# A change to a kernel

A Trainium2 kernel in raw Bass. Each change is traced through the code before it is run; then its result is given, and at the end why.

## The inputs

From the reference program:

~~~python
kernel_name = 'mk_gnn_preln_d2_gnn_r8_0325d6'
~~~

The reference program's inputs, by name, type and shape:

~~~text
x: float32 [6250, 256]
src: int32 [100000]
dst: int32 [100000]
edge_type_2: int32 [100000]
edge_weight: float32 [100000]
L0_gnn_gat_W: float32 [256, 256]
L0_gnn_att_src: float32 [4, 64]
L0_gnn_att_dst: float32 [4, 64]
L0_gnn_gat_bias: float32 [256]
L0_gnn_prelu1_a: float32 [256]
L0_gnn_Wq: float32 [256, 256]
L0_gnn_bq: float32 [256]
L0_gnn_Wk: float32 [256, 256]
L0_gnn_bk: float32 [256]
L0_gnn_Wv: float32 [256, 256]
L0_gnn_bv: float32 [256]
L0_gnn_Wskip: float32 [256, 256]
L0_gnn_bskip: float32 [256]
L0_gnn_prelu2_a: float32 [256]
L1_gnn_W_src: float32 [256, 256]
L1_gnn_W_dst: float32 [256, 256]
L1_gnn_att_src: float32 [2, 8, 32]
L1_gnn_att_dst: float32 [2, 8, 32]
L1_gnn_bias: float32 [256]
L1_gnn_ln1_g: float32 [256]
L1_gnn_ln1_b: float32 [256]
L1_gnn_ln2_g: float32 [256]
L1_gnn_ln2_b: float32 [256]
L1_gnn_ffn_W1: float32 [1024, 256]
L1_gnn_ffn_b1: float32 [1024]
L1_gnn_ffn_W2: float32 [256, 1024]
L1_gnn_ffn_b2: float32 [256]
~~~

## The kernel

This version passes the check below. Parts that the changes do not touch are left out, as marked.

~~~python
import concourse.bass as bass
from concourse import mybir
from contextlib import ExitStack
F32 = mybir.dt.float32
I32 = mybir.dt.int32
BF16 = mybir.dt.bfloat16
ALU = mybir.AluOpType
ACT = mybir.ActivationFunctionType
DVE_ENGINE = mybir.EngineType.DVE
PE_ENGINE = mybir.EngineType.PE
ACT_ENGINE = mybir.EngineType.Activation
P = 128
N = 6250
E = 100000
D = 256
NB = (N + P - 1) // P
# ... lines 17 to 21 left out
G = 16
HALF = G // 2
VISITS = NT + NB - 1
NBATCH = (VISITS + G - 1) // G
assert NBATCH % 2 == 0
VC = (NBATCH * G + P - 1) // P
NV = VC * P
HB = 8
# ... lines 30 to 33 left out
YR = 2 * G
# ... lines 35 to 46 left out
WA = D + 2 * H2
# ... lines 48 to 71 left out
    else:
        eng.reg_mov(reg, value)
        eng.wait_ge(sem, 1)
        eng.wait_ge(sem, reg)
def spread(ap, n):
    return ap.unsqueeze(2).to_broadcast([ap.shape[0], ap.shape[1], n])
def constants(nc, m):
    with ExitStack() as ctx:
        S = Sems(nc, ctx, "const")
        block = ctx.enter_context(nc.Block())
        @block.gpsimd
        def _(pool):
            nc.gpsimd.iota(m.iota[:, :], [[1, P]], base=0, channel_multiplier=0,
                           allow_small_or_imprecise_dtypes=True).then_inc(S["iota"], 1)
            nc.gpsimd.iota(m.pcol[:, :], [[0, 1]], base=0, channel_multiplier=1,
                           allow_small_or_imprecise_dtypes=True).then_inc(S["iota"], 1)
            nc.gpsimd.iota(m.ints[:, :], [[-G, HB]], base=0, channel_multiplier=1).then_inc(S["iota"], 1)
        @block.vector
        def _(dve):
            c = Chain(dve, S["dve"])
            nc.vector.memset(m.half[:, :], -0.5)
            nc.vector.memset(m.ones[:, :], 1.0)
            nc.vector.memset(m.ends[:, :], 0.0)
            nc.vector.memset(m.joined[:, :], 0.0)
            nc.vector.memset(m.joins[:, :, :], 0.0)
            nc.vector.memset(m.runs[:, :], -BIG)
            dve.wait_ge(S["iota"], 3)
            nc.vector.tensor_scalar(m.first_row[:, :], m.ints[:, :], 0, None, ALU.is_equal)
            c.step(nc.vector.tensor_scalar(m.ident[:, :], m.iota[:, :], m.pcol[:, 0:1], None, ALU.is_equal))
            nc.vector.tensor_copy(m.ident16[:, :], m.ident[:, :])
class Phase:
    def __init__(self, m, name, heads, table, width, summed, keys):
        self.name, self.H, self.R = name, heads, heads * G
        self.table, self.W, self.WS = table, width, summed
        self.keys = keys
        self.dot = name == "attn"
        self.typed = name == "typed"
        self.masked_at = {"gat": 2, "attn": 7, "typed": 3}[name]
        self.max_at = {"gat": 10, "attn": 13, "typed": 11}[name]
        self.X = m.big[:, 0:RING * width].rearrange("p (t w) -> p t w", w=width)
        self.Y = m.big[:, RING * width:RING * width + YR * summed].rearrange("p (v w) -> p v w", w=summed)
        self.tails = 0 if self.dot else width - D
        self.tab = m.tab_of(keys)
DOT_AHEAD = 25
VISIT_END = NBATCH * G
LEAD = 2 * G
TB = 5
HOT = 6
EXPAND_AT = (0, 0, 0, 2, 3, 4, 6, 7, 8, 10, 11, 12, 14, 15, 16, 16, 16)
def edge_pass(nc, m, dram, ph):
    H, R, X, Y, K, T = ph.H, ph.R, ph.X, ph.Y, ph.keys, ph.tails
# ... lines 123 to 139 stand in the diff
    logit, shifted, raw = m.logit[:, 0:R], m.shifted[:, 0:R], m.raw[:, 0:R]
    def by_head(ap):
        return ap.rearrange("p (h g) -> p h g", h=H)
    def by_visit(ap):
        return ap.rearrange("p (h g) -> p g h", h=H)
    def column(k, a):
        return m.tables[:, k % TB, a * G:(a + 1) * G]
    def onehot_at(v):
        return m.onehots[:, v % 4, :] if ph.dot else m.onehots[:, v % 8, :]
    hot = 2 if ph.dot else HOT
    def onehot_t(k):
        if ph.dot or k % HOT >= 4:
            return m.onehot_t[:, k % 2, :]
        return m.hot_ring.bitcast(BF16)[:, k % HOT, :]
    turned_onehots = ps[:, 7, 0:4 * P]
    def scaled_at(k):
        return Y[:, k % 2 * G:(k % 2 + 1) * G, :]
    def tails_at(k):
        return m.tails[:, k % 2, :, 0:T]
    def tile_at(slot, width):
        return X[:, bass.ds(slot, 1), 0:width].rearrange("p a w -> p (a w)")
    def slots_of(engine, v, n):
        at = v // G * RECORD + v % G
        return nc.values_load_multi_w_load_instructions(
            m.index[32:33, at:at + n], engines=[engine], min_val=0, max_val=RING - 1,
            skip_runtime_bounds_check_because="a tile's place in the ring is its number modulo the ring")[1]
    def need_of(engine, v):
        at = v // G * RECORD + G + v % G // QUARTER
        return nc.values_load_multi_w_load_instructions(m.index[32:33, at:at + 1], engines=[engine], min_val=1, max_val=NT)[1]
    def needs_of(engine, k):
        at = k * RECORD + G
        return nc.values_load_multi_w_load_instructions(m.index[32:33, at:at + 4], engines=[engine], min_val=1, max_val=NT)[1]
    with ExitStack() as ctx:
        S = Sems(nc, ctx, ph.name)
        block = ctx.enter_context(nc.Block())
        def batch_at(v):
            k, g = (v + G) // G, v % G
            return k if 0 <= k < NBATCH else None, g
        @block.sync
        def _(sp):
            for q in range(NTQ):
                f = q - LAG
                last = None
                if 0 <= f < NTQ - groups:
                    last = sp.value_load(m.index[64:65, f:f + 1], min_val=1, max_val=VISIT_END)
                sp.wait_ge(S[f"rows{q % groups}"], 16 * (q // groups * QUARTER + min(QUARTER, NT - q * QUARTER)))
                sp.sem_inc(S["arrived"], QUARTER)
                if last is not None:
                    sp.wait_ge(S["summed" if ph.dot else "scaled"], last)
                    sp.sem_inc(S["freed"], 1)
        @block.gpsimd
# ... lines 191 to 197 left out
        def _(act):
            def load_tables(k):
                if k >= TB:
                    if ph.dot:
                        act.wait_ge(S["distance"], (k + 1 - TB) * G)
                    act.wait_ge(S["dotted" if ph.dot else "scaled"], (k + 1 - TB) * G)
                act.dma_start(m.tables[:, k % TB, :], dram.tables[k // (P // G), :, k % (P // G), :]).then_inc(S[f"tables{k % TB}"], 16)
            def load_onehots(k):
                if k >= hot:
                    if ph.dot:
# ... lines 208 to 218 left out
            def load_segments(k):
                if k >= 2:
                    act.wait_ge(S["maxes"], k - 1)
                act.dma_start(m.seg[0:R, k % 2, :], dram.segs[k * G:(k + 1) * G, :].unsqueeze(0).to_broadcast([H, G, SEG])).then_inc(S[f"segments{k % 2}"], 16)
                act.dma_start(m.joins[0:RQ:32, k % 2, :], dram.joins[k:k + 1, :, :, :].rearrange("k a t g -> k (a t g)").to_broadcast([RQ // 32, 4 * 2 * G])).then_inc(S[f"joins{k % 2}"], 16)
            def transfers(v):
                for first_at, transfer in {"gat": [(9 - 5 * G, load_positions), (9 - 3 * G, store_onehots), (-2 * G, load_segments), (4 - 2 * G, load_tables)],
                                           "attn": [(9 - 3 * G, load_onehots), (-2 * G, load_segments), (4 - 2 * G, load_tables)],
                                           "typed": [(8 - 4 * G, load_onehots), (-2 * G, load_segments), (4 - 2 * G, load_tables)]}[ph.name]:
# ... lines 228 to 230 left out
            def copy_tails(v):
# ... lines 232 to 236 left out
                nc.scalar.activation(tails_at(k)[:, g, :], X[:, bass.ds(slots[g], 1), D:D + T].rearrange("p a w -> p (a w)"), ACT.Copy).then_inc(S["tails"], 1)
            def weigh(k):
                act.wait_ge(S["shifted"], k + 1)
                if not ph.dot:
                    nc.scalar.activation(scaled_at(k)[:, :, D:D + H], by_visit(shifted), ACT.Exp).then_inc(S["denominators"], 1)
                if k:
                    act.wait_ge(S["rescaled"], k)
                    if not ph.dot:
                        act.wait_ge(S["scaled"], k * G)
                nc.scalar.activation(shrink, grow_ps, ACT.Exp, scale=m.first_hot[:, k:k + 1]).then_inc(S["shrink"], 1)
                if ph.dot:
# ... lines 248 to 251 left out
                else:
                    nc.scalar.activation(raw_weights, by_visit(shifted), ACT.Exp).then_inc(S["weights"], 1)
            def distance(v):
# ... lines 255 to 257 left out
                if v >= SB + 1:
                    act.wait_ge(S["added"], v - SB)
                nc.scalar.activation(m.dist[:, v % 4, :], m.iota[:, :], ACT.Abs, scale=-1.0,
                                     bias=column(k, 0)[:, g:g + 1]).then_inc(S["distance"], 1)
# ... lines 262 to 282 left out
            weigh_at = G - 1 if ph.dot else G - 2
            slots = needs = ()
            for v in range(-5 * G, VISIT_END):
                transfers(v)
                if ph.dot and 0 <= v + 1 < VISIT_END:
                    distance(v + 1)
                if ph.dot and v >= 0:
                    onehot(v)
                if not ph.dot and v % 4 == 1 and 0 <= v + 3 < VISIT_END:
# ... lines 292 to 295 left out
                if ph.name == "gat" and 0 <= v // G + 3 < NBATCH:
# ... lines 297 to 301 left out
                if not ph.dot and 0 <= u < VISIT_END:
                    if u % G == 0:
                        slots = needs = ()
                        slots, needs = slots_of(ACT_ENGINE, u, G), needs_of(ACT_ENGINE, u // G)
                    copy_tails(u)
            if ph.name == "gat":
# ... lines 308 to 310 left out
        def _(pe):
            def block_of(v, n):
                return nc.values_load_multi_w_load_instructions(
                    m.index[0:1, v:v + n], engines=[PE_ENGINE], min_val=0, max_val=NB - 1,
                    skip_runtime_bounds_check_because="visits() keeps them within the blocks")[1]
            def expand(v, blk):
                k, g = divmod(v, G)
                if g == 0:
                    if ph.name == "gat":
# ... lines 320 to 322 left out
                    if not ph.dot and k:
                        pe.wait_ge(S["taken"], k)
                spreading = onehot_t(k)[:, g * P:(g + 1) * P]
                if ph.dot:
# ... lines 327 to 330 left out
                    for s in range(3):
                        last = nc.tensor.matmul(ps[:, exp_banks[v % 3], 0:K], spreading, ph.tab[:, bass.ds(blk, 1), s, :].rearrange("p a k -> p (a k)"),
# ... lines 333 to 340 left out
                    pe.wait_ge(S["onehots"], j)
                for i in range(4):
                    k, g = divmod(4 * j + i, G)
                    last = nc.tensor.matmul(turned_onehots[:, i * P:(i + 1) * P], onehot_t(k)[:, g * P:(g + 1) * P], m.ident16[:, :], start=True, stop=True)
                last.then_inc(S["onehots_turned"], 1)
            def turn_logits(k):
                pe.wait_ge(S["logits"], k + 1)
                if k:
                    pe.wait_ge(S["shrink"], k)
                nc.tensor.transpose(logit_ps, logit, m.ident[:, :]).then_inc(S["turned"], 1)
            def turn_max(k):
                pe.wait_ge(S["growth"], k + 1)
                nc.tensor.matmul(grow_ps, m.ones[0:R, :], m.growth[0:R, 0:H], start=True, stop=True)
                nc.tensor.transpose(max_ps, m.seg_max[0:R, :], m.ident[0:R, 0:R]).then_inc(S["max_turned"], 1)
            blks = slots = ()
            for v in range(-2 * LEAD, VISIT_END):
                if ph.dot:
                    u = v + DOT_AHEAD + 1
                    if 0 <= u < VISIT_END:
                        if u % 4 == 0:
                            blks = block_of(u, 4)
                        expand(u, blks[u % 4])
                else:
                    k, g = (v + 2 * G) // G, v % G
                    for i in range(EXPAND_AT[g], EXPAND_AT[g + 1]) if 0 <= k < NBATCH else ():
                        if i % 4 == 0:
                            blks = block_of(k * G + i, 4)
                        expand(k * G + i, blks[i % 4])
                if v >= 0:
                    if not ph.dot and v % 4 == 0:
                        pe.wait_ge(S["onehots"], v // 4 + 1)
                    pe.wait_ge(S["onehot" if ph.dot else "scaled"], v + 1)
                    if not ph.dot and v % G == 0:
                        pe.wait_ge(S["denominators"], v // G + 1)
                    if v >= SB and (not ph.dot or v == VISIT_END - 1):
                        pe.wait_ge(S["added"], v + 1 - SB)
                    if ph.dot and v % 4 == 0:
                        slots = slots_of(PE_ENGINE, v, 4)
                    rows = tile_at(slots[v % 4], ph.WS) if ph.dot else Y[:, v % YR, :]
                    nc.tensor.matmul(sum_ps(v), onehot_at(v), rows, start=True, stop=True).then_inc(S["summed"], 1)
                if not ph.dot and v % 4 == 0 and 0 <= v + 4 < VISIT_END:
                    turn_onehots((v + 4) // 4)
                k, g = batch_at(v)
                if k is not None:
                    if g == ph.masked_at + 1:
                        turn_logits(k)
                    if g == ph.max_at:
                        turn_max(k)
        @block.vector
        def _(dve):
            seg_bias, first_b, last_b = (lambda k: m.seg[0:R, k % 2, 0:P + 1]), (lambda k: m.seg[0:R, k % 2, P + 1:2 * P + 1]), (lambda k: m.seg[0:R, k % 2, 2 * P + 1:SEG])
# ... lines 392 to 406 stand in the diff
                dve.wait_ge(S["tails"], (k + 1) * G)
                if ph.typed:
                    parts = ps[:, 4:6, 0:8 * 3 * K].rearrange("p a (g s k) -> p a g s k", s=3, k=K)
                    both = m.both.rearrange("p (a g) k -> p a g k", a=2)
                    own = tails_at(k).rearrange("p (a g) w -> p a g w", a=2)
                    nc.vector.tensor_tensor(both, own, parts[:, :, :, 0, :], ALU.add).then_inc(S["with_high"], 1)
                    return
                parts = ps[:, 4, 0:G * 3 * K].rearrange("p (g s k) -> p g s k", s=3, k=K)
                nc.vector.tensor_tensor(by_visit(raw), tails_at(k), parts[:, :, 0, :], ALU.add).then_inc(S["with_high"], 1)
            def add_part(k, s, after, done):
                dve.wait_ge(S[after], k + 1)
                if ph.typed:
                    parts = ps[:, 4:6, 0:8 * 3 * K].rearrange("p a (g s k) -> p a g s k", s=3, k=K)
                    both = m.both.rearrange("p (a g) k -> p a g k", a=2)
                    nc.vector.tensor_tensor(both, both, parts[:, :, :, s, :], ALU.add).then_inc(S[done], 1)
                    return
                parts = ps[:, 4, 0:G * 3 * K].rearrange("p (g s k) -> p g s k", s=3, k=K)
                nc.vector.tensor_tensor(by_visit(raw), by_visit(raw), parts[:, :, s, :], ALU.add).then_inc(S[done], 1)
            def middle_part(k):
                add_part(k, 1, "with_high", "with_middle")
            def low_part(k):
                add_part(k, 2, "with_middle", "taken")
            def type_zero(k):
                dve.wait_ge(S["taken"], k + 1)
                nc.vector.tensor_copy(by_visit(raw), m.both[:, :, 0:H]).then_inc(S["type_zero"], 1)
            def type_one(k):
                dve.wait_ge(S["type_zero"], k + 1)
                dve.wait_ge(S[f"tables{k % TB}"], (k // TB + 1) * 16)
                nc.vector.copy_predicated(by_visit(raw), column(k, 3).bitcast(I32).unsqueeze(2).to_broadcast([P, G, H]), m.both[:, :, H:2 * H]).then_inc(S["type_one"], 1)
            def leaky(k):
                dve.wait_ge(S["type_one" if ph.typed else "taken"], k + 1)
                nc.vector.scalar_tensor_tensor(raw, raw, 0.2, raw, ALU.mult, ALU.max).then_inc(S["leaky"], 1)
            def masked(k):
                dve.wait_ge(S[f"tables{k % TB}"], (k // TB + 1) * 16)
                if ph.dot:
                    dve.wait_ge(S["dotted"], (k + 1) * G)
                    nc.vector.tensor_tensor(logit, raw, column(k, 1), ALU.add).then_inc(S["logits"], 1)
                else:
                    dve.wait_ge(S["leaky"], k + 1)
                    mask = column(k, 1).unsqueeze(1).to_broadcast([P, H, G])
                    nc.vector.tensor_tensor(by_head(logit), by_head(raw), mask, ALU.add).then_inc(S["logits"], 1)
            def scan_ahead(k):
                dve.wait_ge(S["turned"], k + 1)
                dve.wait_ge(S[f"segments{k % 2}"], (k // 2 + 1) * 16)
                if k:
                    dve.wait_ge(S["joined"], k)
                nc.vector.tensor_tensor_scan(ahead, seg_bias(k)[:, 0:P], logit_ps, m.joined_t[0:R, (k + 1) % 2, 64:65], ALU.add, ALU.max).then_inc(S["ahead"], 1)
            def scan_back(k):
                dve.wait_ge(S["ahead"], k + 1)
                nc.vector.tensor_tensor_scan(local[:, ::-1], seg_bias(k)[:, 1:P + 1][:, ::-1], ahead[:, ::-1], -BIG, ALU.add, ALU.max).then_inc(S["local"], 1)
            def ends(k):
                dve.wait_ge(S["local"], k + 1)
                nc.vector.tensor_copy(m.ends[0:R, 0:64].rearrange("p (a n) -> p a n", a=2)[:, :, 0:1],
                                      local[:, 0:P:P - 1].unsqueeze(2)).then_inc(S["ends"], 1)
            def turn_ends(k):
                dve.wait_ge(S["ends"], k + 1)
                nc.vector.transpose(m.ends_t[0:RQ, :], m.ends[0:RQ, :]).then_inc(S["ends_turned"], 1)
            def run_scans(k):
                dve.wait_ge(S["ends_turned"], k + 1)
                dve.wait_ge(S[f"joins{k % 2}"], (k // 2 + 1) * 16)
                nc.vector.tensor_tensor_scan(m.runs[0:RQ, 1:33], joins(k)[:, 0, :], m.ends_t[0:RQ, 32:64], -BIG, ALU.add, ALU.max).then_inc(S["runs"], 1)
                nc.vector.tensor_tensor_scan(m.runs[0:RQ, 33:65][:, ::-1], joins(k)[:, 1, :][:, ::-1], m.ends_t[0:RQ, 0:32][:, ::-1], -BIG, ALU.add, ALU.max).then_inc(S["runs"], 1)
            def from_others(k):
                dve.wait_ge(S["runs"], 2 * k + 2)
                nc.vector.tensor_tensor(m.outer[0:RQ, :].rearrange("p (a n) -> p a n", a=2),
                                        m.runs[0:RQ, 0:68].rearrange("p (a n) -> p a n", a=2)[:, :, 0:32], joins(k)[:, 2:4, :], ALU.add).then_inc(S["outer"], 1)
            def join(k):
                dve.wait_ge(S["outer"], k + 1)
                nc.vector.tensor_tensor(m.joined[0:RQ, 0:64].rearrange("p (a n) -> p a n", a=2), m.outer[0:RQ, :].rearrange("p (a n) -> p a n", a=2),
                                        m.runs[0:RQ, 1:65].rearrange("p (a n) -> p a n", a=2)[:, ::-1, :], ALU.max).then_inc(S["inner"], 1)
            def carry(k):
                dve.wait_ge(S["inner"], k + 1)
                nc.vector.tensor_copy(m.joined[0:RQ, 64:96].rearrange("p (h g) -> p h g", h=2),
                                      m.joined[0:RQ, 32:64].rearrange("p (h g) -> p h g", h=2)[:, :, G - 1:G].to_broadcast([RQ, 2, G])).then_inc(S["carry"], 1)
            def turn_joined(k):
                dve.wait_ge(S["carry"], k + 1)
                nc.vector.transpose(m.joined_t[0:RQ, k % 2, :], m.joined[0:RQ, :]).then_inc(S["joined"], 1)
            def join_first(k):
                dve.wait_ge(S["joined"], k + 1)
                nc.vector.scalar_tensor_tensor(with_first, first_b(k), m.joined_t[0:R, k % 2, 0:1], local, ALU.add, ALU.max).then_inc(S["with_first"], 1)
                nc.vector.tensor_tensor(m.grown[0:R, :], m.joined_t[0:R, (k + 1) % 2, 64:65], m.joined_t[0:R, k % 2, 0:1], ALU.subtract).then_inc(S["shrunk"], 1)
            def join_last(k):
                dve.wait_ge(S["with_first"], k + 1)
                nc.vector.scalar_tensor_tensor(seg_max, last_b(k), m.joined_t[0:R, k % 2, 32:33], with_first, ALU.add, ALU.max).then_inc(S["maxes"], 1)
                dve.wait_ge(S["shrunk"], k + 1)
                nc.vector.tensor_scalar(m.growth[0:R, 0:H], m.first_row[0:R, 0:H], m.grown[0:R, 0:1], m.cont[0:R, k:k + 1], ALU.mult, ALU.mult).then_inc(S["growth"], 1)
            def shift(k):
                dve.wait_ge(S["max_turned"], k + 1)
                if not ph.dot:
                    nc.vector.tensor_tensor(scaled_at(k)[:, :, D + H:D + 2 * H], by_visit(max_ps), spread(column(k, 2), H), ALU.mult)
                nc.vector.tensor_tensor(shifted, logit, max_ps, ALU.subtract).then_inc(S["shifted"], 1)
            def edge_scale(k):
# ... lines 499 to 505 stand in the diff
                    if ph.typed:
# ... lines 507 to 514 stand in the diff
                    dve.wait_ge(S["added"], k * G)
                if ph.dot:
                    row = m.acc[:, bass.ds(blk * WA, ph.WS)]
                    nc.vector.tensor_scalar(row, row, shrink, None, ALU.mult).then_inc(S["rescaled"], 1)
                    return
                row = m.acc[:, bass.ds(blk * WA, D)].rearrange("p (h c) -> p h c", h=H)
                den = m.acc[:, bass.ds(blk * WA + D, H)]
                nc.vector.tensor_tensor(row, row, spread(shrink, D // H), ALU.mult)
                nc.vector.tensor_tensor(den, den, shrink, ALU.mult).then_inc(S["rescaled"], 1)
            def add(v, blk):
                dve.wait_ge(S["summed"], v + 1)
                if v % G == 0:
                    dve.wait_ge(S["rescaled"], v // G + 1)
                else:
                    dve.wait_ge(S["added"], v)
                row = m.acc[:, bass.ds(blk * WA, ph.WS)]
                nc.vector.tensor_tensor(row, row, sum_ps(v), ALU.add).then_inc(S["added"], 1)
            c = ph.masked_at
            summing = {"gat": [(0, 0, source_logits), (0, 1, middle_part), (1, 0, low_part), (1, 1, leaky), (c, 0, masked)],
                       "attn": [(c - 1, 1, masked)],
                       "typed": [(0, 0, source_logits), (0, 1, middle_part), (1, 0, low_part), (1, 1, type_zero), (2, 0, type_one), (2, 1, leaky), (c, 0, masked)]}[ph.name]
            chain = [(c + 3, 0, scan_ahead), (c + 3, 0, scan_back), (c + 3, 1, ends), (c + 3, 1, turn_ends), (c + 4, 0, run_scans), (c + 4, 0, from_others),
                     (c + 4, 1, join), (c + 4, 1, carry), (c + 5, 0, turn_joined), (c + 5, 0, join_first), (c + 5, 1, join_last), (c + 7, 0, shift)]
            parts = summing + (chain if ph.dot else [
                (c + 3, 0, scan_ahead), (c + 3, 1, scan_back), (c + 4, 0, ends), (c + 4, 1, turn_ends), (c + 5, 0, run_scans), (c + 5, 1, from_others),
                (c + 6, 0, join), (c + 6, 1, carry), (c + 7, 0, turn_joined), (c + 7, 1, join_first), (c + 8, 0, join_last),
                (c + 10, 0, shift)])
            nc.vector.memset(m.acc[:, :], 0.0).then_inc(S["cleared"], 1)
            nc.vector.memset(m.joined_t[:, 1, 64:65], -BIG).then_inc(S["cleared"], 1)
# ... lines 544 to 553 stand in the diff
                        scale_rows(v + 1)
                    scale_rows(v + 2)
                if ph.dot and 0 <= v + DOT_AHEAD < VISIT_END:
                    dot(v + DOT_AHEAD)
                k, g = batch_at(v)
# ... lines 559 to 568 stand in the diff
                if v >= 0 and v % G == 0 and v < VISIT_END:
                    rescale(v // G, blks[0])
class Space:
    def __init__(self, tensor, at=0):
        self.tensor, self.at = tensor, at
    def take(self, *shape):
        n = 1
        for s in shape:
            n *= s
        ap = self.tensor[:, self.at:self.at + n]
        self.at += n
        assert self.at <= self.tensor.shape[1], self.at
        if len(shape) == 2:
            ap = ap.rearrange("p (a b) -> p a b", a=shape[0])
        if len(shape) == 3:
            ap = ap.rearrange("p (a b c) -> p a b c", a=shape[0], b=shape[1])
        return ap
U = 4
XB = 8
def node_blocks(eng, *stages):
    last = max(lag for lag, _ in stages)
    start = last + U
    start += (NB - start) % U
    def turn(i, r):
        for lag, stage in stages:
            b = i - lag
            if not isinstance(b, int) or 0 <= b < NB:
                stage(b, (r - lag) % U)
    for i in range(start):
        turn(i, i)
    with eng.Fori(0, (NB - start) // U) as j:
        for r in range(start, start + U):
            turn(j * U + r, r)
    for i in range(NB, NB + last):
        turn(i, i)
def landed(eng, sem, b, p):
    eng.wait_ge(sem, (b - p) * (16 // U) + 16)
def vacated(eng, sem, b, p, buffers=U):
    if not (isinstance(b, int) and b < buffers):
        eng.wait_ge(sem, (b - p) * (16 // buffers))
def all_landed(eng, S, name):
    for p in range(U):
        eng.wait_ge(S[f"{name}{p}"], 16 * ((NB - p + U - 1) // U))
def use(eng, sem, b, ahead=0):
    if isinstance(b, int):
        if b - ahead >= 0:
            eng.wait_ge(sem, b - ahead + 1)
    else:
        eng.wait_ge(sem, b + (1 - ahead))
def as_row(v, n=P):
    return v.rearrange("(a n) -> a n", a=1).to_broadcast([n, v.shape[0]])
def rows_of(t, b, width=None):
# ... lines 621 to 638 left out
def layernorm_stats(nc, dve, S, x, st, b, idle, tag="ln"):
# ... lines 640 to 644 left out
def inverse_root(nc, pool, S, m, st, b, tag="ln"):
    use(pool, S[tag + "_var"], b)
    nc.gpsimd.tensor_tensor(st[:, 9:10], st[:, 8:9], m.half[:, :], ALU.pow).then_inc(S[tag + "_rstd"], 1)
def visits_and_nodes_in(nc, m, args, dram):
# ... lines 649 to 651 left out
    before = [v_.take(NV // 2).bitcast(BF16) for _ in range(2)]
# ... lines 653 to 655 left out
    last_dst, last_blk, tile_i = (v_.take(VC).bitcast(I32) for _ in range(3))
# ... lines 657 to 672 left out
    x, h, hT, row, st, rest = n_.take(XB, D), n_.take(U, D), n_.take(2, D), n_.take(U, W0), n_.take(U, 10), n_.take(NB, H0)
    tab = m.tab_of(H0)
    ps = m.psum
# ... lines 676 to 681 left out
    with ExitStack() as ctx:
        S = Sems(nc, ctx, "first")
        block = ctx.enter_context(nc.Block())
        @block.sync
        def _(sp):
# ... lines 687 to 729 left out
            records = m.index[32:33, 0:NBATCH * RECORD].rearrange("a (k r) -> a k r", r=RECORD)
            sp.dma_start(m.index[0:1, 0:VISIT_END], dram.by_column[0:VISIT_END].rearrange("(a n) -> a n", a=1)).then_inc(S["end"], 16)
            sp.dma_start(records[:, :, 0:G], dram.by_column[NV:NV + VISIT_END].rearrange("(a k g) -> a k g", a=1, g=G)).then_inc(S["end"], 16)
            sp.dma_start(records[:, :, G:RECORD], dram.by_quarter[NV // 2:NV // 2 + VISIT_END // 4].rearrange("(a k g) -> a k g", a=1, g=4)).then_inc(S["end"], 16)
            sp.dma_start(m.index[64:65, 0:NV // 4], dram.by_quarter[3 * NV // 4:NV].rearrange("(a n) -> a n", a=1)).then_inc(S["end"], 16)
# ... lines 735 to 773 left out
        def _(act):
# ... lines 775 to 780 left out
            def copy_row(b):
                if 0 <= b < NB:
# ... lines 783 to 786 left out
                    nc.scalar.activation(row[:, b % U, :], ps[:, 2 + b % 2, 0:W0], ACT.Copy).then_inc(S["row"], 1)
            def store(b):
                if 0 <= b < NB:
                    act.wait_ge(S["row"], b + 1)
                    act.dma_start(dram.t0[b * P:(b + 1) * P, :], row[:, b % U, 0:T0]).then_inc(S[f"row_stored{b % U}"], 16)
# ... lines 792 to 815 left out
        def _(pe):
# ... lines 817 to 824 left out
            def project(b):
                if 0 <= b < NB:
# ... lines 827 to 829 left out
                    if b >= 2:
                        pe.wait_ge(S["row"], b - 1)
# ... lines 832 to 886 left out
        def _(dve):
# ... lines 888 to 903 left out
            def own_logits(b):
                if 0 <= b < NB:
                    dve.wait_ge(S["row"], b + 1)
                    nc.vector.tensor_copy(m.self_logit[:, b, 0:2 * H0], row[:, b % U, D:W0]).then_inc(S["self"], 1)
# ... lines 908 to 924 left out
            c_.step(nc.vector.tensor_scalar(last_blk, last_dst, 7, None, ALU.arith_shift_right))
            c_.step(nc.vector.tensor_tensor(v_end, last_blk, v_idx, ALU.add))
# ... lines 927 to 929 left out
                nc.vector.tensor_scalar(before[c % 2], v_row, v_end[:, c:c + 1], None, ALU.is_gt).then_inc(S["before"], 1)
# ... lines 931 to 956 left out
            nc.vector.tensor_scalar(tile_last, v_end, 1.0, float(VISIT_END), ALU.add, ALU.min)
            c_.step(nc.vector.tensor_scalar(visit_need, t_idx, float(NT - 1), 1.0, ALU.min, ALU.add))
            c_.step(nc.vector.tensor_tensor(laps, spread(visit_need, (NT - 1) // RING), v_row[:, RING:NT:RING].unsqueeze(1).to_broadcast([P, VC, (NT - 1) // RING]), ALU.is_gt))
# ... lines 960 to 1023 left out
def by_heads(ap, H):
    return ap.rearrange("p (h c) -> p h c", h=H)
def one(ap):
    return ap.rearrange("p a k -> p (a k)")
def share_tiles(sp_, H):
    return sp_.take(NB, H), sp_.take(NB, H)
def exponentials(nc, act, S, t, blocks=slice(0, NB), group=0):
# ... lines 1031 to 1033 left out
def head_shares(nc, m, dve, S, H, src_at, dst_at, eps, t, keep, own, meanwhile=None, blocks=slice(0, NB), group=0):
    acc = m.acc[:, :].rearrange("p (b w) -> p b w", b=NB)
    den, top = acc[:, blocks, D:D + H], acc[:, blocks, D + H:D + 2 * H]
    src, dst = m.self_logit[:, blocks, src_at:src_at + H], m.self_logit[:, blocks, dst_at:dst_at + H]
# ... lines 1038 to 1064 left out
def nodes_mid(nc, m, args, dram, sp_):
# ... lines 1066 to 1077 left out
    ps = m.psum
    with ExitStack() as ctx:
        S = Sems(nc, ctx, "mid")
# ... lines 1081 to 1172 left out
        def _(dve):
            def spread_bias():
# ... lines 1175 to 1178 left out
                nc.vector.tensor_copy(bqs, spread(bq, P)).then_inc(S["bqs"], 1)
# ... lines 1180 to 1183 left out
            def output(b, p):
                use(dve, S["x1"], b, U)
                nc.vector.tensor_tensor(by_heads(t1[:, p, :], H0), by_heads(acc_rows(m, b, 0, D), H0), spread(one(keep[:, bass.ds(b, 1), :]), D // H0), ALU.mult).then_inc(S["kept"], 1)
# ... lines 1187 to 1210 left out
def nodes_between(nc, m, args, dram, sp_):
# ... lines 1212 to 1219 left out
    row, st = sp_.take(2, W2), sp_.take(U, 10)
    rest = m.acc[:, 0:NB * 2 * H2].rearrange("p (b k) -> p b k", b=NB)
    tab = m.tab_of(2 * H2)
    ps = m.psum
    with ExitStack() as ctx:
        S = Sems(nc, ctx, "between")
# ... lines 1226 to 1260 left out
        def _(act):
# ... lines 1262 to 1284 left out
            def copy_row(b, p):
# ... lines 1286 to 1288 left out
                nc.scalar.activation(row[:, p % 2, :], ps[:, 6 + p % 2, 0:W2], ACT.Copy).then_inc(S["row"], 1)
            def store(b, p):
                use(act, S["row"], b)
                act.dma_start(rows_of(dram.t2, b), row[:, p % 2, 0:T2]).then_inc(S[f"row_stored{p % 2}"], 16)
# ... lines 1293 to 1297 left out
        def _(pe):
# ... lines 1299 to 1328 left out
            def project(b, p):
                use(pe, S["hT"], b)
                use(pe, S["row"], b, 2)
# ... lines 1332 to 1339 left out
        def _(dve):
# ... lines 1341 to 1388 left out
            dve.wait_ge(S["row"], NB)
            split3(c, nc, lambda s: tab[:, :, s, :], m.self_logit[:, :, 2 * H2:4 * H2], rest)
def nodes_ffn(nc, m, args, dram, sp_):
# ... lines 1392 to 1405 left out
    ps = m.psum
    with ExitStack() as ctx:
        S = Sems(nc, ctx, "ffn")
# ... lines 1409 to 1427 left out
        def _(pool):
            def own_rows(b, p):
# ... lines 1430 to 1436 left out
                nc.gpsimd.tensor_tensor(by_heads(t2[:, p % 2, :], H2), by_heads(xs[:, p, :], H2), spread(one(own[:, bass.ds(b, 1), :]), D // H2), ALU.mult).then_inc(S["own"], 1)
# ... lines 1438 to 1516 left out
        def _(dve):
# ... lines 1518 to 1525 left out
            def joined(b, p):
                use(dve, S["z"], b, 2)
                nc.vector.tensor_tensor(by_heads(t1[:, p % 2, :], H2), by_heads(acc_rows(m, b, 0, D), H2), spread(one(keep[:, bass.ds(b, 1), :]), D // H2), ALU.mult).then_inc(S["kept"], 1)
# ... lines 1529 to 1552 left out
                nc.vector.tensor_tensor(v[:, p % 2, :], v[:, p % 2, :], u[:, p, :], ALU.add).then_inc(S["v_sum"], 1)
                use(dve, S["v_sum"], b)
                layernorm_stats(nc, dve, S, v[:, p % 2, :], st2[:, p, :], b, idle, "l2")
            def output(b, p):
                use(dve, S["l2_rstd"], b)
                vacated(dve, S[f"out_stored{p}"], b, p)
                nc.vector.tensor_scalar(o[:, p, :], v[:, p % 2, :], st2[:, p, 6:7], st2[:, p, 9:10], ALU.subtract, ALU.mult).then_inc(S["vn"], 1)
            head_shares(nc, m, dve, S, H2, 0, 2 * H2, 0.0, t, keep, own, None, groups[0])
            dve.wait_ge(S["keep_share"], 1)
            node_blocks(dve, (7, output), (5, residual), (2, normalize), (0, attention))
class Held:
    pass
def build_program(nc, x, edges, weights, src_by_edge, gat_W, att_src0, att_dst0, gat_bias, prelu1, Wq_t, bq, Wk_t, Wv, bv, Wskip, bskip, prelu2,
                  W_src, W_src_t, W_dst, att_src1, att_dst1, bias1, ln1_g, ln1_b, ln2_g, ln2_b, W1_t, b1, W2_t, b2, out):
    args = Held()
    (args.x, args.gat_W, args.att_src0, args.att_dst0, args.gat_bias, args.prelu1) = (x, gat_W, att_src0, att_dst0, gat_bias, prelu1)
    (args.Wq_t, args.bq, args.Wk_t, args.Wv, args.bv, args.Wskip, args.bskip, args.prelu2) = (Wq_t, bq, Wk_t, Wv, bv, Wskip, bskip, prelu2)
    (args.W_src, args.W_src_t, args.W_dst, args.att_src1, args.att_dst1, args.bias1) = (W_src, W_src_t, W_dst, att_src1, att_dst1, bias1)
    (args.ln1_g, args.ln1_b, args.ln2_g, args.ln2_b, args.W1_t, args.b1, args.W2_t, args.b2, args.out) = (ln1_g, ln1_b, ln2_g, ln2_b, W1_t, b1, W2_t, b2, out)
    m, dram = Held(), Held()
    dram.edges, dram.weights, args.src_by_edge = edges, weights, src_by_edge
    with ExitStack() as ctx:
        def sb(name, shape, dt=F32):
            return ctx.enter_context(nc.sbuf_tensor(name, shape, dt))
        def dr(name, shape, dt=F32):
            return nc.dram_tensor(name, shape, dt, kind="Internal").ap()
        dram.rel16 = dr("visit_positions", [NV * P], BF16)
        dram.onehot_t = dr("onehots", [NBATCH, P, G * P], BF16)
        dram.scal = dr("visit_scalars", [3, NV])
        dram.tables = dr("edge_tables", [VC, P, P // G, A * G])
        dram.by_column = dr("visit_places", [4 * NV], I32)
        dram.by_quarter = dr("quarter_places", [NV], I32)
        dram.segs = dr("visit_segments", [NV, SEG])
        dram.joins = dr("visit_joins", [NV // G, 4, 2, G])
        dram.t0 = dr("table_gat", [NP, T0])
        dram.t1 = dr("table_attn", [NP, W1])
        dram.t2 = dr("table_typed", [NP, T2])
        dram.skip = dr("skip_rows", [NP, D])
        dram.x2 = dr("x_after_layer0", [NP, D])
        dram.h1 = dr("h_layer1", [NP, D])
        m.big = sb("big", [P, BIGW])
        m.arena = m.big[:, 0:ARENA]
        m.acc = sb("acc", [P, NB * WA])
        m.index, m.src = sb("index", [P, NBATCH * RECORD], I32), sb("src_by_edge", [P, NT + 1], I32)
        kept = Space(m.big[:, :], RING * T2 + YR * WA)
        small_tab = kept.take(NB * 3 * H2)
        m.rel_row = kept.take(2, G * P // 2)
        m.self_logit = kept.take(NB, 4 * H2)
        m.hot_ring = Space(m.big[:, :], kept.at).take(HOT - 2, G * P // 2)
        def tab_of(keys):
            whole = m.big[:, ARENA:BIGW] if keys == WQ else small_tab
            return whole.bitcast(BF16)[:, 0:NB * 3 * keys].rearrange("p (b s k) -> p b s k", b=NB, s=3)
        m.tab_of = tab_of
        m.iota, m.pcol, m.ident = sb("iota", [P, P]), sb("pcol", [P, 1]), sb("ident", [P, P])
        m.ident16 = sb("ident16", [P, P], BF16)
        m.half, m.ones = sb("half", [P, 1]), sb("ones", [P, P])
        m.ints, m.head_int = sb("ints", [P, HB], I32), sb("head_int", [P, 2 * HB], I32)
        m.first_row = sb("first_row", [P, HB])
        m.first_hot, m.cont = sb("first_hot", [P, NBATCH]), sb("cont", [P, NBATCH])
        m.tables, m.seg, m.joins = sb("tables", [P, TB, A * G]), sb("seg", [P, 2, SEG]), sb("joins", [P, 2, 4 * 2 * G])
        m.onehot_t = sb("onehot_t", [P, 2, G * P], BF16)
        m.onehots = sb("onehots_or_distances", [P, 8, P])
        m.dist = m.onehots[:, 4:8, :]
        m.raw, m.logit, m.shifted = sb("raw", [P, P]), sb("logit", [P, P]), sb("shifted", [P, P])
        m.ahead, m.local, m.with_first, m.seg_max = sb("ahead", [P, P]), sb("local", [P, P]), sb("with_first", [P, P]), sb("seg_max", [P, P])
        m.ends, m.ends_t = sb("ends", [P, 64]), sb("ends_t", [P, 64])
        m.runs, m.outer = sb("runs", [P, 68]), sb("outer", [P, 64])
        m.joined, m.joined_t = sb("joined", [P, 96]), sb("joined_t", [P, 2, 96])
        m.grown, m.growth, m.shrink = sb("grown", [P, 1]), sb("growth", [P, HB]), sb("shrink", [P, HB])
        m.weight, m.neg_weight = sb("weight", [P, 2, G]), sb("neg_weight", [P, 2, G])
        scratch = sb("dot_products", [P, 3 * WQ])
        m.junk = scratch[:, :].rearrange("p (a w) -> p a w", a=3)
        m.tails = scratch[:, 0:2 * G * TAIL].rearrange("p (k g t) -> p k g t", k=2, g=G)
        m.both = scratch[:, 2 * G * TAIL:2 * G * TAIL + G * 2 * HB].rearrange("p (g h) -> p g h", g=G)
        m.psum = ctx.enter_context(nc.psum_tensor("psum", [P, 8, 512], F32))
        constants(nc, m)
        visits_and_nodes_in(nc, m, args, dram)
        edge_pass(nc, m, dram, Phase(m, "gat", H0, dram.t0, T0, W0, H0))
        nodes_mid(nc, m, args, dram, Space(m.arena))
        edge_pass(nc, m, dram, Phase(m, "attn", 1, dram.t1, W1, WQ, WQ))
        nodes_between(nc, m, args, dram, Space(m.arena))
        edge_pass(nc, m, dram, Phase(m, "typed", H2, dram.t2, T2, WA, 2 * H2))
        nodes_ffn(nc, m, args, dram, Space(m.arena))
_INS = ["x", "edges", "weights", "src_by_edge", "L0_gnn_gat_W", "L0_gnn_att_src", "L0_gnn_att_dst", "L0_gnn_gat_bias", "L0_gnn_prelu1_a",
        "Wq_by_output", "L0_gnn_bq", "Wk_by_output", "L0_gnn_Wv", "L0_gnn_bv", "L0_gnn_Wskip", "L0_gnn_bskip",
        "L0_gnn_prelu2_a", "L1_gnn_W_src", "W_src_by_input", "L1_gnn_W_dst", "L1_gnn_att_src", "L1_gnn_att_dst", "L1_gnn_bias", "L1_gnn_ln1_g",
        "L1_gnn_ln1_b", "L1_gnn_ln2_g", "L1_gnn_ln2_b", "ffn_W1_by_input", "L1_gnn_ffn_b1", "ffn_W2_by_input", "L1_gnn_ffn_b2"]
def kernel(**inputs):
    import numpy as _np
    import concourse.bacc as _bacc
    from concourse import mybir as _mybir
    from concourse.bass_utils import run_bass_kernel_spmd as _run
    def tiled(a, fill):
        return _np.concatenate([a, _np.full((NT + 1) * P - a.shape[0], fill, a.dtype)]).reshape(NT + 1, P)
    given = {k: _np.ascontiguousarray(v) for k, v in inputs.items()}
    dst = given["dst"]
    given["edges"] = _np.stack([tiled(dst, PAD_NODE), tiled(dst[1:], PAD_NODE),
                                tiled(given["edge_type_2"], 0)], axis=1).reshape(NT + 1, 3 * P)
    given["src_by_edge"] = tiled(given["src"], 0).T
    given["weights"] = tiled(given["edge_weight"], 0)
    given["Wq_by_output"] = given["L0_gnn_Wq"].T
    wk, bk = given["L0_gnn_Wk"], given["L0_gnn_bk"]
    given["Wk_by_output"] = _np.concatenate([wk.T, bk[:, None]], axis=1)
    given["W_src_by_input"] = given["L1_gnn_W_src"].T
    given["ffn_W1_by_input"] = given["L1_gnn_ffn_W1"].T
    given["ffn_W2_by_input"] = given["L1_gnn_ffn_W2"].T
    given["x"] = _np.concatenate([given["x"], _np.zeros((NP - N, D), given["x"].dtype)])
    nc = _bacc.Bacc("TRN2", target_bir_lowering=False, num_devices=1)
    arrays, args = {}, []
# ... lines 1662 to 1669 left out
~~~

## The check

Each version is built for the chip and then run in the instruction-level simulator with its race detector on. The run must end, and the outputs must be finite and agree with the reference within bounds. A version can fail by a data race, a semaphore race, a deadlock, NaN or inf, wrong values, a read of memory that it has not written, or a refusal by the build. The simulator fills memory that was never written with NaN and refuses most reads of bytes that still belong to an earlier tile.

## Change 1, to the kernel above

~~~diff
--- before.py
+++ after.py
@@ -123,17 +123,16 @@
     RQ = max(R, 32)
     ps = m.psum
     groups = RING // QUARTER
-    SB = 4 if ph.name == "gat" else 3
+    sum_banks = {"gat": (0, 1, 2, 3, 5), "attn": (0, 1, 2), "typed": (0, 1, 2, 3)}[ph.name]
+    SB = len(sum_banks)
     exp_banks = (3, 4, 5)
     per_bank = G if not ph.typed else G // 2
     def sum_ps(v):
-        return ps[:, v % SB, 0:ph.WS]
+        return ps[:, sum_banks[v % SB], 0:ph.WS]
     def expanded_at(g):
         return ps[:, 4 + g // per_bank, (g % per_bank) * 3 * K:(g % per_bank + 1) * 3 * K]
-    weight_bank = 5 if ph.name == "gat" else 3
-    raw_weights = ps[:, weight_bank, 0:R].rearrange("p (g h) -> p g h", g=G)
-    row_weights = ps[:, weight_bank, P:P + R].rearrange("p (g h) -> p g h", g=G) if ph.typed else raw_weights
-    shrink = m.shrink[:, 0:H] if ph.dot else ps[:, weight_bank, 2 * P:2 * P + H]
+    raw_weights = ps[:, 6, 3 * P:3 * P + R].rearrange("p (g h) -> p g h", g=G)
+    shrink = m.shrink[:, 0:H] if ph.dot else ps[:, 6, 2 * P + HB:2 * P + HB + H]
     logit_ps = ps[0:R, 6, 0:P]
     max_ps = ps[:, 6, P:P + R]
     grow_ps = ps[:, 6, 2 * P:2 * P + H]
@@ -392,15 +391,15 @@
             ahead, local, with_first, seg_max = m.ahead[0:R, :], m.local[0:R, :], m.with_first[0:R, :], m.seg_max[0:R, :]
             def joins(k):
                 return m.joins[0:RQ, k % 2, :].rearrange("p (a n) -> p a n", a=4)
-            def blocks_of(k):
+            def blocks_of(v):
                 return nc.values_load_multi_w_load_instructions(
-                    m.index[0:1, k * G:(k + 1) * G], engines=[DVE_ENGINE], min_val=0, max_val=NB - 1,
+                    m.index[0:1, v:v + 4], engines=[DVE_ENGINE], min_val=0, max_val=NB - 1,
                     skip_runtime_bounds_check_because="visits() keeps them within the blocks")[1]
             def dot(v):
                 dve.wait_ge(S["expanded"], v + 1)
                 if v % G == 0 and v:
                     dve.wait_ge(S["logits"], v // G)
-                nc.vector.scalar_tensor_tensor(m.junk[:, v % 3, 0:K], ps[:, exp_banks[v % 3], 0:K], 1.0, tile_at(slots[v % G], K), ALU.mult, ALU.mult,
+                nc.vector.scalar_tensor_tensor(m.junk[:, v % 3, 0:K], ps[:, exp_banks[v % 3], 0:K], 1.0, tile_at(slots[v % 4], K), ALU.mult, ALU.mult,
                                                accum_out=m.raw[:, v % G:v % G + 1]).then_inc(S["dotted"], 1)
             def source_logits(k):
                 dve.wait_ge(S["expanded"], k + 1)
@@ -499,7 +498,7 @@
                 if not ph.typed:
                     return
                 dve.wait_ge(S["weights"], k + 1)
-                nc.vector.tensor_tensor(row_weights, raw_weights, spread(column(k, 4), H), ALU.mult).then_inc(S["edge_scale"], 1)
+                nc.vector.tensor_tensor(raw_weights, raw_weights, spread(column(k, 4), H), ALU.mult).then_inc(S["edge_scale"], 1)
             def scale_rows(v):
                 k, g = divmod(v, G)
                 if g == 0:
@@ -507,8 +506,8 @@
                         dve.wait_ge(S["edge_scale"], k + 1)
                     else:
                         dve.wait_ge(S["weights"], k + 1)
-                row = tile_at(slots[g], D).rearrange("p (h c) -> p h c", h=H)
-                nc.vector.tensor_tensor(Y[:, v % YR, 0:D].rearrange("p (h c) -> p h c", h=H), row, spread(row_weights[:, g, :], D // H), ALU.mult).then_inc(S["scaled"], 1)
+                row = tile_at(slots[g % 4], D).rearrange("p (h c) -> p h c", h=H)
+                nc.vector.tensor_tensor(Y[:, v % YR, 0:D].rearrange("p (h c) -> p h c", h=H), row, spread(raw_weights[:, g, :], D // H), ALU.mult).then_inc(S["scaled"], 1)
             def rescale(k, blk):
                 dve.wait_ge(S["shrink"], k + 1)
                 if k:
@@ -544,10 +543,9 @@
             dve.wait_ge(S["cleared"], 2)
             blks = slots = ()
             for v in range(-3 * G, VISIT_END + 1):
-                u = v + (DOT_AHEAD if ph.dot else 1)
-                if 0 <= u < VISIT_END and u % G == 0:
-                    slots = ()
-                    slots = slots_of(DVE_ENGINE, u, G)
+                u = v + (DOT_AHEAD if ph.dot else 2)
+                if 0 <= u < VISIT_END and u % 4 == 0:
+                    slots = slots_of(DVE_ENGINE, u, 4)
                 if not ph.dot and 0 <= v + 2 < VISIT_END and (v + 2) % G:
                     if (v + 2) % G == 1:
                         edge_scale((v + 1) // G)
@@ -559,10 +557,10 @@
                 for at, place, part in parts:
                     if k is not None and (at, place) == (g, 0):
                         part(k)
-                if 0 <= v < VISIT_END and v % G == 0:
-                    last_blk, blks = (blks[G - 1] if v else None), blocks_of(v // G)
+                if 0 <= v < VISIT_END and v % 4 == 0:
+                    last_blk, blks = (blks[3] if v else None), blocks_of(v)
                 if v >= 1:
-                    add(v - 1, last_blk if v % G == 0 and v < VISIT_END else blks[(v - 1) % G])
+                    add(v - 1, last_blk if v % 4 == 0 and v < VISIT_END else blks[(v - 1) % 4])
                 for at, place, part in parts:
                     if k is not None and (at, place) == (g, 1):
                         part(k)
~~~

### Trace

1. The diff, hunk by hunk.
- Hunk 1: `sum_banks` sets gat to (0,1,2,3,5) with SB 5, attn to (0,1,2) with SB 3, typed to (0,1,2,3) with SB 4. `raw_weights` moves to bank 6 from column 3P, non-dot `shrink` to bank 6 from column 2P+HB, and `row_weights` is removed.
- Hunk 2: DVE `blocks_of(v)` loads 4 entries of `m.index[0:1]`; `dot` reads `slots[v % 4]`.
- Hunk 3: `edge_scale` multiplies `raw_weights` in place.
- Hunk 4: `scale_rows` reads `slots[g % 4]` and `raw_weights`.
- Hunk 5: the slot load uses `u = v + 2` for non-dot and takes 4 slots when `u % 4 == 0`; `slots = ()` is dropped.
- Hunk 6: `blks` is reloaded every 4 visits and `last_blk = blks[3]`.

2. Bank 6 layout in fp32 columns. `logit_ps` takes 0:128, `max_ps` 128:128+R, `grow_ps` 256:256+H, `shrink` 264:264+H, `raw_weights` 384:384+R. The slice `m.logit[:, 0:R]` of a [P, P] tile gives R ≤ 128, so H ≤ 8 = HB. The last column is at most 511 and the ranges are disjoint. The byte ranges fit.

3. Sum banks. In gat, `expanded_at` uses bank 4 (per_bank = G), bank 7 holds `turned_onehots`, and bank 5 lost `raw_weights`, so it is free. In typed, banks 4 and 5 hold the expansion and bank 3 lost the weights. Reuse is guarded by `pe.wait_ge(S["added"], v + 1 - SB)`. Gat, v=5: `sum_banks[0]` = 0, and the wait `added >= 1` is `add(0)`, the reader of bank 0. At v=9 bank 5 waits for `added >= 5`, which is `add(4)`. The modulus and the wait use the same SB, so the reuse is ordered. Attn keeps its values.

4. Who touches bank 6 now in gat and typed? PE writes it in `turn_logits` and `turn_max`. ACT reads `grow_ps` and writes `shrink` and `raw_weights` in `weigh`. DVE reads `logit_ps` in `scan_ahead`, `max_ps` in `shift`, `raw_weights` in every `scale_rows`, and `shrink` in `rescale`; in typed, `edge_scale` also reads and writes `raw_weights`. The accesses in `scale_rows`, `edge_scale` and `rescale` are new to this bank, and so are the ACT writes. The Trainium skill, "PSUM — Partial Sum Buffer", states that two engines on the same bank and quadrant at once collide even at disjoint columns, so guarding goes by bank and not by address. All of these operands span 128 partitions or start at partition 0, so they share quadrant 0.

5. Does `turn_logits(k)` on PE overlap DVE reads of `raw_weights`? Its waits are `pe.wait_ge(S["logits"], k + 1)` and `pe.wait_ge(S["shrink"], k)`. Take gat, k=1. `batch_at(v)` gives k=1 for v=0..15 with g=v. DVE runs `masked(1)` at v=2 (place 0) and increments `logits` to 2. PE issues the transpose at g = `masked_at + 1`, v=3, after the sum matmul that needs `scaled >= 4`; `scale_rows(3)` was issued at v=1. `shrink >= 1` was met by `weigh(0)` earlier. On DVE, v=3 begins with `scale_rows(5)`, which reads `raw_weights[:, 5, :]` in bank 6. v=4 issues `scale_rows(6)` and v=5 `scale_rows(7)`. With g ≠ 0, these have no wait. The first DVE wait on the transpose is `dve.wait_ge(S["turned"], k + 1)` in `scan_ahead`, at g = c+3 = 5, after `scale_rows(7)`. So the PE write to columns 0:128 and the DVE reads of columns from 384 in `scale_rows(5..7)` have no semaphore between them in either direction. Before the change, those reads went to bank 5. This is a bank conflict between PE and DVE that nothing orders.

6. The same question for `turn_max(1)` at g = `max_at` = 10. It waits only on `S["growth"] >= 2`, incremented by `join_last` at DVE g = c+8 = 10. DVE goes on to v=11, `scale_rows(13)`, and v=12, `scale_rows(14)`. The wait `S["max_turned"]` comes in `shift` at g = 12, place 0, after both. The matmul into `grow_ps` and the transpose into `max_ps` are unordered against those two reads. This second conflict has the same kind. Both recur for every k from 1 to NBATCH−1, and in typed with the positions shifted by one.

7. ACT within `weigh(k)`. The write of `shrink` and the write of `raw_weights` follow `shifted >= k+1`, `rescaled >= k` and `scaled >= k*G`, so DVE has finished `shift(k)` and every scale of batch k−1. DVE reads the new weights only after `S["weights"]`, the last ACT access. `turn_logits(k+1)` waits for `logits >= k+2`, which DVE increments after that wait. For k=0, no scale runs before `weigh(0)`. These accesses are ordered. The line that calls `weigh` is left out.

8. `rescale(k)` reads `shrink` at v = 16k, after `S["shrink"] >= k+1`. PE's next write of bank 6 waits for `logits` from `masked` at v = 16k+2, which is later on DVE. The Trainium skill, "PSUM — Partial Sum Buffer", calls the VectorE queue strict FIFO, and `add(16k)` waits on `rescaled` at v = 16k+1, before `masked`. That wait orders the read.

9. In-place `edge_scale`. It has one PSUM tensor input, `raw_weights`, and one SBUF input, `column(k, 4)`. The output is fp32 into PSUM with the same pattern as the input, which is legal for VectorE. ACT writes those bytes first, under `S["weights"]`. `scale_rows` with g=0 waits on `edge_scale`. No printed line reads the unscaled weights afterwards, since the denominators come from a separate Exp into `scaled_at(k)`.

10. Slot indices for non-dot. At v=−2, u=0 loads slots 0..3, and no scale runs because (v+2) % G = 0. At v=−1 `scale_rows(0)` and `scale_rows(1)` use `slots[0]` and `slots[1]`. At v=2, u=4 reloads before `scale_rows(4)`. At v=14, u=16 loads 16..19; `scale_rows(15)` already ran at v=13. At v=15, visits 16 and 17 use entries 0 and 1. With `at = v // G * RECORD + v % G`, four entries never cross a record. For dot, the load and `dot(u)` share the same u. Each visit gets its own slot.

11. Block indices. At v=0 `blks` = blocks 0..3 and `rescale(0, blks[0])` uses block entry 0. At v=4, `last_blk` = entry 3 serves `add(3)`, and `blks` becomes 4..7. At v=16, `add(15)` takes `last_blk` and `rescale(1)` takes entry 16. At v = VISIT_END no reload happens, and `blks[(v-1) % 4]` = `blks[3]` is the last visit. The values match the earlier indexing. Dropping `slots = ()` leaves at most 8 slot values and about 8 block values live, fewer than before.

12. Weighing. The indexing, the sum banks, the bounds and the operand rules hold, and no wait count changed in a way that forms a cycle: the larger SB only loosens PE's wait. The bytes in bank 6 are disjoint, so the failure lies in the bank and not in the addresses. The missing order in steps 5 and 6 is present in the program on every schedule. It is met first in the gat pass at batch 1, where `turn_logits(1)` writes bank 6 while `scale_rows(5)` to `scale_rows(7)` read it. The forecast is a data race in the form of a PSUM bank conflict on bank 6.

Verdict before the run: it fails with a data race (chance of passing: 14 in 100).

### Result

The version failed with a data race.

~~~text
PsumBankConflict: PSUM bank conflict (core 0): PE WRITE(psum) and the earlier DVE READ(psum) both use PSUM bank 6, partitions 0-31, and nothing orders them: the earlier instruction is DVE instruction #478 and engine PE is only synchronized with DVE instructions through #476.
Prior Instruction I-34078 : DVE TensorTensor out=[dt.float32@big_set+12760:[[30403, 128], [1, 256]]] in=[dt.float32@big_set:R[DVE_tmp_34083][[30403, 128], [1, 256]], dt.float32@psum_set+3476:[[4096, 128], [1, 4], [0, 64]]] op=AluOpType.mult  update:S[gat_scaled]++1
Current Instruction I-20791 :  PE Matmult wait:S[gat_shrink]>=1 out=[dt.float32@psum_set+3072:[[4096, 64], [1, 128]]] in=[dt.float32@ident_set:[[128, 128], [1, 128]], dt.float32@logit_set:[[128, 128], [1, 64]]] start_tensor_calc=True stop_tensor_calc=True is_transpose=True tile_size=(128, 64) tile_position=(0, 0)  update:S[gat_turned]++1
~~~

## Trying a fix

Steps 5 and 6 found it: DVE #478 is `scale_rows(5)`, reading column 3476 − 3072 = 404 of bank 6; I-20791 is `turn_logits`, and PE knows DVE only through #476. Every PSUM bank has PE writes, so `raw_weights` needs SBUF: `big` behind `hot_ring`.

~~~diff
--- before.py
+++ after.py
@@ -132,5 +132,5 @@
     def expanded_at(g):
         return ps[:, 4 + g // per_bank, (g % per_bank) * 3 * K:(g % per_bank + 1) * 3 * K]
-    raw_weights = ps[:, 6, 3 * P:3 * P + R].rearrange("p (g h) -> p g h", g=G)
+    raw_weights = m.edge_weights[:, 0:R].rearrange("p (g h) -> p g h", g=G)
     shrink = m.shrink[:, 0:H] if ph.dot else ps[:, 6, 2 * P + HB:2 * P + HB + H]
     logit_ps = ps[0:R, 6, 0:P]
@@ -1597,5 +1597,7 @@
         m.rel_row = kept.take(2, G * P // 2)
         m.self_logit = kept.take(NB, 4 * H2)
-        m.hot_ring = Space(m.big[:, :], kept.at).take(HOT - 2, G * P // 2)
+        beyond = Space(m.big[:, :], kept.at)
+        m.hot_ring = beyond.take(HOT - 2, G * P // 2)
+        m.edge_weights = beyond.take(P)
         def tab_of(keys):
             whole = m.big[:, ARENA:BIGW] if keys == WQ else small_tab
~~~

The `scale_rows` and `edge_scale` accesses leave bank 6, while `weights` and `scaled` still order the SBUF bytes between ACT and DVE. `shrink` may stay, by step 8. The risks are the 128 columns at the end of `big`, whose bound `Space.take` asserts, and left-out lines: the dot branch likely does not use `raw_weights`, since its table covers those bytes. The extra sum banks keep their waits, so passing is likely. Chance of passing: 85 in 100.

The patched version passed the check.

The run confirms that `raw_weights` in `big` ends the conflict without new waits, which cures the fault; it was not run on a chip. PE writes in every bank do not by themselves force the weights into SBUF: semaphores that order the accesses would also do, as they do for `shrink`. `sum_banks`, the loads of four and `shrink` in bank 6 stay. Given up are the weights' place in PSUM and 128 further columns of `big`. That the dot branch leaves `raw_weights` alone was a guess at left-out lines, and the pass proves no single hunk. The printed code shows no further place to mend.

## Why change 1 failed

The rule that decides the case comes from the Trainium skill, "PSUM — Partial Sum Buffer": two engines that access one bank × quadrant at the same time collide even at disjoint columns. Before the change, the weight reads went to `weight_bank` (5 in gat, 3 in typed), which PE did not write in those passes.

On a chip, an overlap in time raises `PSUM_COLLISION` (status 1004) and can give DVE wrong weights (not run).

The trace in hindsight. Step 5 decided it, with the bank rule from step 4.

The conflict of step 6, `turn_max` against `scale_rows(13)` and `scale_rows(14)`, was not reported because the run stopped earlier. The patched version does not have it, since its weights are in SBUF.

The patched version keeps `sum_banks` and the loads of four, so steps 3, 10 and 11 hold in the simulator as to banks and indices. It also keeps `shrink` in bank 6, and the pass agrees with the order that step 8 gives for `rescale`. The in-place `edge_scale` on PSUM from step 9 was not run, since the first run ended in the gat pass and the patch moves the operand to SBUF.

Step 7 rested on the left-out call of `weigh`. The count of live values in step 11 was a guess about the builder.

To carry over. When a raw Bass change moves a PSUM operand into free columns of a bank that another engine uses, list every engine's accesses to that bank and, for each pair on different engines that share a quadrant, find the order that semaphores give, directly or through a chain. Disjoint columns in one bank × quadrant give no protection.
